# A change to a kernel

A Trainium2 kernel in Tile for eight cores. Each change is traced through the code before it is run; then its result is given, and at the end why.

## The inputs

From the reference program:

~~~python
kernel_name = 'mk_seq_postln_d1_jaxref_r8_cc7ee3'
~~~

The reference program's inputs, by name, type and shape, before any split over the cores:

~~~text
L0_attn_x: bfloat16 [4, 1024, 128]
L0_attn_Wq: bfloat16 [128, 128]
L0_attn_bq: bfloat16 [128]
L0_attn_Wk: bfloat16 [128, 128]
L0_attn_bk: bfloat16 [128]
L0_attn_Wv: bfloat16 [128, 128]
L0_attn_bv: bfloat16 [128]
L0_attn_Wo: bfloat16 [128, 128]
L0_attn_bo: bfloat16 [128]
L0_attn_phase_modulators: bfloat16 [16, 16]
L0_attn_interference_weights: bfloat16 [16]
L0_ffn_router_w: bfloat16 [128, 9]
L0_ffn_router_b: bfloat16 [9]
L0_ffn_w1: bfloat16 [8, 128, 512]
L0_ffn_w2: bfloat16 [8, 512, 128]
~~~

## The kernel

This version passes the check below. Parts that the changes do not touch are left out, as marked.

~~~python
import math
import ml_dtypes
import numpy as np
from concourse import bass, mybir
N_CORES = 8
H, W, D = 16, 16, 8
E_DIM = 128
SEQ, QN = 1024, 512
KT = SEQ // 128
QC = QN // 128
J = 3
NE, F = 8, 512
EPS = 1e-5
LOG2E = 1.0 / math.log(2.0)
T_SCALE = LOG2E / math.sqrt(D) * 256.0
MAGIC = 12582912.0
TWO_PI = 2.0 * math.pi
TWO_PI_HI = 6.28125
PI_HI = 3.140625
KERR = 2.7e-18 * 1000000.0
LIMIT = (100.0 * 256.0 / T_SCALE) ** 2
VS = 32 * H
BF = mybir.dt.bfloat16
# ... lines 24 to 27 left out
ALU = mybir.AluOpType
ACT = mybir.ActivationFunctionType
AX = mybir.AxisListType
NT = 2 * H
PA_BUFS, UD_BUFS, UP_BUFS, NZ_BUFS, NM_BUFS = 4, 6, 3, 12, 3
GROUPS = ((0, 8), (8, 16), (16, 24), (24, 28), (28, 30), (30, 32))
def grp(T):
    return next(g for g in GROUPS if g[0] <= T < g[1])
def n_chunks(g):
    return 2 if g[1] - g[0] == 8 else 4
def slots(T):
    n_act = 4 if T % 5 == 2 else 3
    gd = T % 4
    order = [(gd + k) % 4 for k in range(4)]
    lin = [(g, 0) for g in order] + [(g, 1) for g in order[:4 - n_act]]
    act = [(g, 1) for g in order[4 - n_act:]]
    if n_act == 3:
        a, b, c = order[1:]
        seq = [(gd, 0, 0), (a, 0, 0), (gd, 0, 1), (b, 0, 0), (c, 0, 0), (gd, 0, 2), (a, 0, 1), (gd, 1, 0), (b, 0, 1), (c, 0, 1),
               (gd, 1, 1), (a, 0, 2), (gd, 1, 2), (b, 0, 2), (c, 0, 2)]
    else:
        seq = [(g, 0, j) for j in range(J) for g in order]
    assert len(seq) == J * len(lin)
    return [(T, g, i, j) for g, i, j in seq], [(T, g, i, 0) for g, i in act]
def plan():
    STEP, DT, LAT = 0.265, 0.02, 0.25
    lin, act, need = [], [], {}
    for T in range(NT):
# ... lines 56 to 63 left out
    ops = []
    free = dict(PE=0.0, ACT=0.5, DVE=0.6, POOL=0.0)
    done = {}
    queue = {g: [] for g in range(4)}
    cur = {g: None for g in range(4)}
    bufs = dict(ACT=PA_BUFS, DVE=UD_BUFS, POOL=UP_BUFS)
    owner, sc_free, rel = {}, [0.0, 0.0], []
    score_n, evac_n, full_prev = 0, 0, False
    norm_q, rb_out, wo_q, wo_cnt = [], [], [], 0
    nz_free, nm_free = NZ_BUFS, NM_BUFS
    pre = dict(PE=[], ACT=[], DVE=[], POOL=[])
    for hv in range(2):
        pre["PE"].append((("vproj", hv), 1.7, 0.8 + 1.7 * hv, None, False))
    for hv, j in ((0, 0), (1, 0), (0, 1), (1, 1), (0, 2), (1, 2)):
        pre["DVE"].append((("vscale", hv, j), 1.15, 0.0, ("vproj", hv), False))
    for n in range(12):
        pre["PE"].append((("proj", n), 0.25, 6.0 + 1.2 * n, None, True))
        pre["ACT"].append((("hi", n), 0.5, 0.0, ("proj", n), False))
        if n < 9:
            pre["DVE"].append((("lo", n), 0.66, 0.0, ("hi", n), False))
        else:
            pre["PE"].append((("nrm", n), 0.3, 0.0, ("hi", n), False))
    for eng, key, dur, dep in (("DVE", ("chk", 0), 0.5, ("nrm", 11)), ("PE", ("chk", 1), 0.5, ("chk", 0)),
                               ("DVE", ("chk", 2), 0.7, ("chk", 1)), ("PE", ("chk", 3), 0.1, ("chk", 2)),
                               ("DVE", ("chk", 4), 0.3, ("chk", 3))):
        pre[eng].append((key, dur, 0.0, dep, False))
    nz_done, zc_done, norm_n = 0, 0, 0
    t = 0.0
    def have(key, lat=LAT):
        return key in done and done[key] + lat <= t
    def run(eng, dur, op, key=None):
        ops.append((t, len(ops), op))
        free[eng] = t + dur
        if key:
            done[key] = t + dur
    while wo_cnt < NT:
        for r in [r for r in rel if r[0] <= t]:
            rel.remove(r)
            bufs[r[1]] += 1
        for eng in pre:
            if free[eng] <= t and pre[eng]:
                key, dur, t0, dep, sc = pre[eng][0]
                if t >= t0 and (dep is None or have(dep)):
                    ok = [x for x in sc_free if x <= t] if sc else [0]
                    if ok:
                        if sc:
                            sc_free.remove(ok[0])
                        pre[eng].pop(0)
                        run(eng, dur, key, key)
                        if key[0] == "lo" or (key[0] == "hi" and key[1] >= 9):
# ... lines 114 to 135 left out
        if free["DVE"] <= t:
# ... lines 137 to 140 left out
            elif rb_out and have(("rb", rb_out[0])) and nm_free:
                T = rb_out.pop(0)
# ... lines 143 to 147 left out
        for eng, dur in (("DVE", 1.2), ("POOL", 3.65)):
# ... lines 149 to 157 left out
        if free["PE"] <= t:
# ... lines 159 to 171 left out
            elif norm_q and sc_ok and have(("recip", grp(norm_q[0])[0])) and (
                    len(rb_out) == 0 and (t - done.get(("norm", norm_q[0] - 1), 0) > 5 or nz_free < 3 or score_n == 4 * H)):
                T = norm_q.pop(0)
# ... lines 175 to 178 left out
            elif wo_q and have(("norm", wo_q[0])):
                T = wo_q.pop(0)
# ... lines 181 to 184 left out
            else:
                mms = []
                for g in range(4):
# ... lines 188 to 193 left out
                    if cur[g]:
                        k, kt = cur[g]
                        T = k[0]
# ... lines 197 to 217 left out
    ident = np.eye(128, dtype=np.float32)
    sel = np.zeros((128, 248), np.float32)
# ... lines 220 to 227 left out
    tab = np.concatenate([sel, blk, seliw.reshape(128, -1)], 1)
# ... lines 229 to 231 left out
def input_shard_spec():
    return {"L0_attn_x": (("core_a", "core_b"), None, None)}
def kernel(tc, ins, outs):
# ... lines 235 to 242 left out
    def row(name):
        return ins[name][:].rearrange("(o n) -> o n", o=1)
    half = nc.sync.partition_id() % 2
    with tc.sbuf_pool(name="const", bufs=1) as cp, \
# ... lines 247 to 249 left out
        wp = wp_cm.__enter__()
        sp_cm = tc.sbuf_pool(name="setup", bufs=1)
        sp = sp_cm.__enter__()
        xk = sp.tile([128, KT, E_DIM], BF, name="xk")
        ident = sp.tile([128, 128], BF, name="ident")
        pmb = sp.tile([128, W * H], BF, name="pmb")
        wraw = sp.tile([128, 3, 128], BF, name="wraw")
        braw = sp.tile([1, 3, 128], BF, name="braw")
        mask = cp.tile([128, 2], F32, name="mask")
        tab = sp.tile([128, tab_np.shape[1]], BF, name="tab")
        identf = cp.tile([128, 128], F32, name="identf")
        iw16 = sp.tile([16, 1], BF, name="iw16")
        bo = cp.tile([1, 128], BF, name="bo")
        xq = cp.tile([128, QC, E_DIM], BF, name="xq")
        rw = cp.tile([128, NE + 1], BF, name="rw")
        rb = cp.tile([1, NE + 1], BF, name="rb")
        nc.sync.dma_start(out=xk[:].rearrange("p (u c) e -> p u (c e)", u=2), in_=x[0].rearrange("(u p c) e -> p u (c e)", u=2, p=128))
        nc.scalar.dma_start(out=pmb[:], in_=ins["L0_attn_phase_modulators"][:, :].rearrange("w h -> (w h)").partition_broadcast(128))
        nc.sync.dma_start(out=ident[:], in_=ident_d[:, :])
        nc.scalar.dma_start(out=wraw[:, 0, :], in_=ins["L0_attn_Wq"][:, :])
        nc.sync.dma_start(out=wraw[:, 1, :], in_=ins["L0_attn_Wk"][:, :])
        nc.sync.dma_start(out=braw[:, 0, :], in_=row("L0_attn_bq"))
        nc.sync.dma_start(out=braw[:, 1, :], in_=row("L0_attn_bk"))
        nc.sync.dma_start(out=mask[:], in_=mask_d[:, :])
        nc.sync.dma_start(out=wraw[:, 2, :], in_=ins["L0_attn_Wv"][:, :])
        nc.sync.dma_start(out=braw[:, 2, :], in_=row("L0_attn_bv"))
        nc.sync.dma_start(out=tab[:], in_=tab_d[:, :])
        nc.sync.dma_start(out=identf[:], in_=identf_d[:, :])
        nc.sync.dma_start(out=iw16[:], in_=ins["L0_attn_interference_weights"][:].rearrange("(n o) -> n o", o=1))
        nc.sync.dma_start(out=bo[:], in_=row("L0_attn_bo"))
        nc.sync.dma_start(out=xq[:], in_=x[0, bass.ds(half * QN, QN), :].rearrange("(p c) e -> p c e", p=128))
        nc.sync.dma_start(out=rw[:], in_=ins["L0_ffn_router_w"][:, :])
        nc.sync.dma_start(out=rb[:], in_=row("L0_ffn_router_b"))
        woe = cp.tile([128, H, 128], BF, name="woe")
        wo_v = ins["L0_attn_Wo"][:, :].rearrange("(h d) e -> d h e", d=D)
        ENGINES = {mybir.EngineType.PE, mybir.EngineType.Activation, mybir.EngineType.DVE, mybir.EngineType.Pool}
        scratch = sp.tile([128, 1], F32, name="scratch")
        ones = cp.tile([1, 128], BF, name="ones")
        wpad = sp.tile([128, 2, 16, 4, 8], BF, name="wpad")
        bpad = sp.tile([1, 2, 16, 4, 8], BF, name="bpad")
        vst = cp.tile([128, J * KT * VS + 16], BF, name="vst")
        c2 = sp.tile([128, W * H], F32, name="c2")
        kk = sp.tile([128, W * H], F32, name="kk")
        cexp = cp.tile([128, W * H], F32, name="cexp")
        cdve = cp.tile([128, W * H], F32, name="cdve")
        xkT = sp.tile([128, SEQ], BF, name="xkT")
        bcol = cp.tile([128, 10], F32, name="bcol")
        mbc = cp.tile([128, 8], F32, name="mbc")
        QT = [cp.tile([128, QN], BF, name=f"QT{i}") for i in range(4)]
        KTt = [cp.tile([128, SEQ], BF, name=f"KT{i}") for i in range(4)]
        projs, his, sqs = {}, {}, {}
        half_pe = nc.tensor.partition_id() % 2
        xq_cols = xkT[:, bass.ds(half_pe * QN, QN)]
        def vblk(j, k0, k1, lo, hi):
            return vst[:, 16 + (j * KT + k0) * VS:16 + (j * KT + k1) * VS].rearrange("p (a m) -> p a m", m=32)[:, :, lo:hi]
        def wblk(n, i):
            return wpad[:, n, 4 * i:4 * i + 4].rearrange("p g r d -> p (g r d)")
        def pad_heads(eng, dst, src, n, h0, h1):
            eng.tensor_copy(dst[:, n, h0:h1], src[:, n, D * h0:D * h1].rearrange("p (h d) -> p h d", d=D).unsqueeze(2).to_broadcast([src.shape[0], h1 - h0, 4, D]))
        def emit_proj(n):
            if n < 9:
# ... lines 311 to 315 left out
            if n == 9:
                nps = pp.tile([128, 2], F32, name="nbp", tag="zc", bufs=1)
                for k in range(2):
                    nc.tensor.matmul(nps[:, k:k + 1], lhsT=braw[:, k, :], rhs=ones[:, 0:1], start=True, stop=True)
                nc.scalar.copy(bcol[:, 8:10], nps[:])
            projs[n] = pp.tile([128, 512], F32, name="pj", tag="sc", bufs=2)
            nc.tensor.matmul(projs[n][:], lhsT=w_, rhs=xq_cols if m == 0 else xkT[:, 512 * cc:512 * cc + 512], start=True, stop=True)
        def split_hi(ps, m, i):
            hi_t = sp.tile([128, 512], BF, name="hi_t", bufs=2)
            nc.scalar.activation(hi_t[:], ps, ACT.Identity, bias=mbc[:, 4 * m + i:4 * m + i + 1], scale=mask[:, m:m + 1])
            return hi_t
        def split_lo(dst, ps, hi_t, m, i):
            nc.vector.scalar_tensor_tensor(dst, ps, bcol[:, 4 * m + i:4 * m + i + 1], hi_t[:], op0=ALU.add, op1=ALU.add)
        def emit_hi(n):
            if n < 9:
                i, m = n // 3 + 1, min(n % 3, 1)
                his[n] = split_hi(projs[n][:], m, i)
            else:
                m = min(n - 9, 1)
                sqs[n] = sp.tile([128, 512], BF, name="sq", bufs=2)
                nc.scalar.activation(sqs[n][:], projs[n][:], ACT.Square, bias=bcol[:, 8 + m:9 + m])
        def emit_lo(n):
            i, m, cc = n // 3 + 1, min(n % 3, 1), max(n % 3 - 1, 0)
            dst = QT[i][:] if m == 0 else KTt[i][:, 512 * cc:512 * cc + 512]
            split_lo(dst, projs[n][:], his[n], m, i)
        with tc.manual_schedule(engines=ENGINES):
            nc.gpsimd.memset(vst[:, J * KT * VS:], 0.0)
            nc.gpsimd.memset(vst[:, 12 * VS:24 * VS].rearrange("p (a m) -> p a m", m=32)[:, :, 0:16], 0.0)
            pad_heads(nc.gpsimd, wpad, wraw, 0, 0, 4)
            pad_heads(nc.gpsimd, wpad, wraw, 1, 0, 4)
            for j in range(J):
                nc.gpsimd.memset(vblk(j, 0, KT, 8, 9), scales[j])
            for n in range(2):
                pad_heads(nc.gpsimd, wpad, wraw, n, 4, 16)
            nc.vector.memset(ones[:], 1.0)
            nc.vector.memset(scratch[:], 0.0)
            nc.scalar.activation(scratch[:], scratch[:], ACT.Sin)
            nc.vector.memset(vst[:, 0:12 * VS].rearrange("p (a m) -> p a m", m=32)[:, :, 0:16], 0.0)
            nc.vector.tensor_scalar(kk[:], pmb[:], 1.0 / math.pi, MAGIC, op0=ALU.mult, op1=ALU.add)
            nc.vector.tensor_scalar(kk[:], kk[:], MAGIC, None, op0=ALU.subtract)
            nc.vector.scalar_tensor_tensor(c2[:], kk[:], -PI_HI, pmb[:], op0=ALU.mult, op1=ALU.add)
            nc.vector.scalar_tensor_tensor(c2[:], kk[:], -(math.pi - PI_HI), c2[:], op0=ALU.mult, op1=ALU.add)
            nc.vector.tensor_scalar(c2[:], c2[:], 3.1415925, -3.1415925, op0=ALU.min, op1=ALU.max)
            for hv in range(2):
                tp = pp.tile([128, 512], BF, name="tp", tag="pv", bufs=2)
                for c in range(4):
                    nc.tensor.transpose(tp[:, 128 * c:128 * c + 128], xk[:, 4 * hv + c, :], ident[:])
                if hv == 1:
                    for n in range(2):
                        pad_heads(nc.vector, bpad, braw, n, 0, 16)
                (nc.scalar.copy if hv == 0 else nc.vector.tensor_copy)(xkT[:, 512 * hv:512 * hv + 512], tp[:])
            bps = pp.tile([128, 10], F32, name="bps", tag="wo", bufs=1)
            for n in range(2):
                for i in range(4):
                    nc.tensor.matmul(bps[:, 4 * n + i:4 * n + i + 1], lhsT=bpad[:, n, 4 * i:4 * i + 4].rearrange("p g r d -> p (g r d)"), rhs=ones[:, 0:1], start=True, stop=True)
            nc.vector.tensor_copy(bcol[:, 0:8], bps[:, 0:8])
            for n in range(2):
                nc.vector.tensor_scalar(mbc[:, 4 * n:4 * n + 4], bcol[:, 4 * n:4 * n + 4], mask[:, n:n + 1], None, op0=ALU.mult)
            nc.scalar.activation(c2[:], c2[:], ACT.Sin)
            blocks = []
            for m, cc, tag, bufs in ((0, 0, "zc", 1), (1, 0, "pv", 2), (1, 1, "pv", 2)):
                ps = pp.tile([128, 512], F32, name="pj0", tag=tag, bufs=bufs)
                nc.tensor.matmul(ps[:], lhsT=wblk(m, 0), rhs=xkT[:, 512 * cc:512 * cc + 512] if m else xq_cols, start=True, stop=True)
                blocks.append((KTt[0][:, 512 * cc:512 * cc + 512] if m else QT[0][:], ps, split_hi(ps[:], m, 0), m))
            nc.scalar.activation(scratch[:], scratch[:], ACT.Exp)
            nc.vector.tensor_tensor(c2[:], c2[:], c2[:], op=ALU.mult)
            for dst, ps, hi_t, m in blocks:
                split_lo(dst, ps[:], hi_t, m, 0)
            nc.vector.tensor_scalar(cdve[:], c2[:], -0.5, 0.5, op0=ALU.mult, op1=ALU.add)
            nc.vector.tensor_scalar(cexp[:], c2[:], -math.log(2.0) / 256.0, math.log(2.0) / 256.0, op0=ALU.mult, op1=ALU.add)
        vps = {}
        def emit_vproj(hv):
            vps[hv] = ps = pp.tile([128, 512], F32, name="pv0", tag="wo" if hv == 0 else "zc", bufs=1)
            for c in range(4):
                kt = 4 * hv + c
                nc.tensor.matmul(ps[:, 128 * c:128 * c + 128], lhsT=xkT[:, 128 * kt:128 * kt + 128], rhs=wraw[:, 2, :], start=True, stop=False)
                nc.tensor.matmul(ps[:, 128 * c:128 * c + 128], lhsT=ones[:], rhs=braw[:, 2, :], start=False, stop=True)
        def emit_vscale(hv, j):
            src = vps[hv][:].rearrange("p (a d) -> p a d", d=D)
            hi_v, lo_v = vblk(j, 4 * hv, 4 * hv + 4, 0, 7), vblk(j, 4 * hv, 4 * hv + 4, 9, 16)
            nc.vector.tensor_scalar(vblk(j, 4 * hv, 4 * hv + 4, 0, 8), src, scales[j], None, op0=ALU.mult)
            nc.vector.scalar_tensor_tensor(lo_v, src[:, :, 0:7], scales[j], hi_v, op0=ALU.mult, op1=ALU.subtract)
        sel = cp.tile([128, 248], F32R, name="sel")
        selb = cp.tile([128, 16, 128], F32R, name="selb")
        iwc = cp.tile([128, 2], F32, name="iwc")
        rwf = cp.tile([128, NE + 1], F32, name="rwf")
        flag = cp.tile([1, 1], I32, name="flag")
        chk = {}
        def emit_nrm(n):
            if n == 9:
                chk["np"] = pp.tile([128, KT + QC, H], F32, name="nps", tag="zc", bufs=1)
            for c in range(4):
                nc.tensor.matmul(chk["np"][:, 4 * (n - 9) + c, :], lhsT=sqs[n][:, 128 * c:128 * c + 128], rhs=tab[:, 248:264], start=True, stop=True)
        def emit_chk(k):
            if k == 0:
                chk["nm"] = sp.tile([128, 2, H], F32, name="nm")
                for n, (a, b) in enumerate(((0, QC), (QC, QC + KT))):
                    nc.vector.tensor_reduce(chk["nm"][:, n, :], chk["np"][:, a:b, :].rearrange("p c h -> p h c"), axis=AX.X, op=ALU.max)
            elif k == 1:
                chk["nmp"] = pp.tile([16, 2, 128], F32, name="nmp", tag="zc", bufs=1)
                for n in range(2):
                    nc.tensor.transpose(chk["nmp"][:, n, :], chk["nm"][:, n, :], identf[:])
            elif k == 2:
                nmx = sp.tile([16, 2], F32, name="nmx")
                chk["pr"] = sp.tile([16, 1], F32, name="nprod")
                nc.vector.tensor_reduce(nmx[:], chk["nmp"][:], axis=AX.X, op=ALU.max)
                nc.vector.tensor_tensor(chk["pr"][:], nmx[:, 0:1], nmx[:, 1:2], op=ALU.mult)
            elif k == 3:
                chk["pt"] = pp.tile([1, 16], F32, name="npt", tag="zc", bufs=1)
                nc.tensor.transpose(chk["pt"][:], chk["pr"][:], identf[0:16, 0:16])
                chk["iw"] = pp.tile([128, 2], F32, name="iwp", tag="zc", bufs=1)
                for par in range(2):
                    nc.tensor.matmul(chk["iw"][:, par:par + 1], lhsT=tab[0:16, 264 + 128 * par:392 + 128 * par], rhs=iw16[:], start=True, stop=True)
            else:
                nmax = sp.tile([1, 1], F32, name="nmax")
                nc.vector.tensor_reduce(nmax[:], chk["pt"][:], axis=AX.X, op=ALU.max)
                nc.vector.tensor_scalar(flag[:], nmax[:], LIMIT, None, op0=ALU.is_le)
                nc.vector.tensor_scalar(flag[:], flag[:], -1.0, 1.0, op0=ALU.mult, op1=ALU.add)
                nc.vector.tensor_copy(iwc[:], chk["iw"][:])
                nc.gpsimd.tensor_copy(sel[:], tab[:, 0:248])
                nc.gpsimd.tensor_copy(selb[:].rearrange("p v (s m) -> p (v s) m", m=16), ident[:].unsqueeze(2).to_broadcast([128, 128, 16]))
                nc.gpsimd.memset(woe[:], 0.0)
                nc.gpsimd.tensor_copy(rwf[:], rw[:])
                for s in range(8):
                    nc.sync.dma_start(out=woe[16 * s:16 * s + 8, :, :], in_=wo_v)
                    nc.sync.dma_start(out=woe[16 * s + 9:16 * s + 16, :, :], in_=wo_v[0:7])
        t16s, scs, tiles, pvs, nzs, zcs, rs, rbps, nms = {}, {}, {}, {}, {}, {}, {}, {}, {}
        pools = {}
        def col_of(T, g, i):
            w, h = 4 * (2 * (T % 2) + i) + g, T // 2
            return slice(w * H + h, w * H + h + 1)
        def emit_score(h, c):
            i, g = h // 4, h % 4
            if c == 0:
                t16s[h] = tp16.tile([128, SEQ * QN // 128], I16, name="t16", bufs=2)
            ps = scs[h, c] = pp.tile([128, 1024], F32, name="sc", tag="sc", bufs=2)
            for b in range(2):
                kt = 2 * c + b
                nc.tensor.matmul(ps[:, 512 * b:512 * b + 512], lhsT=KTt[i][32 * g:32 * g + 24, 128 * kt:128 * kt + 128],
                                 rhs=QT[i][32 * g:32 * g + 24, :], start=True, stop=True)
        def emit_evac(h, c):
            nc.scalar.activation(t16s[h][:, 1024 * c:1024 * c + 1024], scs[h, c][:], ACT.Copy, scale=T_SCALE)
        def emit_act_exp(key):
            T, g, i, j = key
            tiles[key] = pt = wp.tile([128, SEQ * QN // 128], BF, name="pa", bufs=PA_BUFS)
            nc.scalar.activation(pt[:], t16s[T // 2][:], ACT.Exp, scale=cexp[:, col_of(T, g, i)])
        def emit_lin_exp(key, on_pool):
            T, g, i, j = key
            if on_pool:
                ut = wp.tile([128, SEQ * QN // 128], I16, name="up", bufs=UP_BUFS)
            else:
                ut = wp.tile([128, SEQ * QN // 128], I16, name="ud", bufs=UD_BUFS)
            tiles[key] = ut.bitcast(BF)
            (nc.gpsimd if on_pool else nc.vector).tensor_scalar(
                ut[:], t16s[T // 2][:], cdve[:, col_of(T, g, i)], 16256.0 + 128.0 * shifts[j], op0=ALU.mult, op1=ALU.add)
        def emit_pv(mms):
            for (T, g, i, j), kt, first, last in mms:
                if T not in pvs:
                    pvs[T] = pp.tile([128, QN], F32, name="pv", tag="pv", bufs=2)
                base = (j * KT + kt) * VS + 32 * (T // 2) + (16 if i == 0 else 0)
                nc.tensor.matmul(pvs[T][32 * g:32 * g + 32, :], lhsT=vst[:, base:base + 32],
                                 rhs=tiles[T, g, i, j][:, 512 * kt:512 * kt + 512], start=first, stop=last)
        def emit_nz(T):
            if T == 0:
                sp_cm.__exit__(None, None, None)
                pools["cm"] = tc.sbuf_pool(name="norm", bufs=1, reuse_waits="tile")
                pools["nz"] = pools["cm"].__enter__()
            nzs[T] = pools["nz"].tile([128, QN], F32R, name="nz", bufs=NZ_BUFS)
            nc.scalar.copy(nzs[T][:], pvs[T][:])
        def emit_zc(T):
            a, b = grp(T)
            n, nch = b - a, n_chunks((a, b))
            cw, rows = QN // nch, 128 // nch
            if T == a:
                zcs[a] = pp.tile([128, cw], F32, name="zc", tag="zc", bufs=1)
            offs = [rows * c + 8 * tl for c in range(nch) for tl in range(T - a, rows // 8, n)]
            for k, off in enumerate(offs):
                c = off // rows
                nc.tensor.matmul(zcs[a][:], lhsT=sel[:, 120 - off:248 - off], rhs=nzs[T][:, cw * c:cw * c + cw],
                                 start=(T == a and k == 0), stop=(T == b - 1 and k == len(offs) - 1))
        def emit_recip(a):
            cw = QN // n_chunks(grp(a))
            rs[a] = pools["nz"].tile([128, cw], F32R, name="r", bufs=2)
            with nc.allow_low_precision(reason="float32r holds what the matmul reads"):
                nc.vector.reciprocal(rs[a][:], zcs[a][:])
        def emit_rb(T):
            a, b = grp(T)
            nch = n_chunks((a, b))
            cw, rows = QN // nch, 128 // nch
            rbps[T] = pp.tile([128, QN], F32, name="rbp", tag="sc", bufs=2)
            for c in range(nch):
                nc.tensor.matmul(rbps[T][:, cw * c:cw * c + cw], lhsT=selb[:, rows * c // 8 + T - a, :], rhs=rs[a][:], start=True, stop=True)
        def emit_norm(T):
            nms[T] = pools["nz"].tile([128, QN], BF, name="nm", bufs=NM_BUFS)
            nc.vector.scalar_tensor_tensor(nms[T][:], nzs[T][:].bitcast(F32), iwc[:, T % 2:T % 2 + 1], rbps[T][:], op0=ALU.mult, op1=ALU.mult)
        def emit_wo(T, last):
            if "wo" not in pools:
                pools["wo"] = pp.tile([128, QC, E_DIM], F32, name="wo", tag="wo", bufs=1)
                for c in range(QC):
                    nc.tensor.matmul(pools["wo"][:, c, :], lhsT=ones[:], rhs=bo[:], start=(c == 0), stop=False)
            wo = pools["wo"]
            for c in range(QC):
                nc.tensor.matmul(wo[:, c, :], lhsT=nms[T][:, 128 * c:128 * c + 128], rhs=woe[:, T // 2, :],
                                 start=False, stop=last and c == QC - 1)
# ... lines 520 to 522 left out
        res = cp.tile([128, QC, E_DIM], F32, name="res")
# ... lines 524 to 526 left out
        w1 = tp16.tile([128, NE, F], BF, name="w1", tag="t16", bufs=2)
        w2 = tp16.tile([128, NE, 4, E_DIM], BF, name="w2", tag="t16", bufs=2)
# ... lines 529 to 535 left out
        with tc.If(unsafe, preferred_fallthrough_block=False):
            with tc.sbuf_pool(name="redo", bufs=1) as fp:
                att = fp.tile([128, H, QC, D], F32, name="att")
                iwr = fp.tile([128, W], BF, name="iwr")
                iwf = fp.tile([128, W], F32, name="iwf")
                wof = fp.tile([128, E_DIM], BF, name="wof")
                bof = fp.tile([128, E_DIM], BF, name="bof")
# ... lines 543 to 552 left out
                with tc.For_i(0, H * QC, 1) as n:
                    qh = fp.tile([24, 128], BF, name="qh")
                    kh = fp.tile([24, SEQ], BF, name="kh")
                    nc.sync.dma_start(out=qh[:], in_=qd[bass.ds(n * 32, 24), :])
                    nc.sync.dma_start(out=kh[:], in_=kd[bass.ds((n // QC) * 32, 24), :])
                    acc = fp.tile([128, SEQ], F32, name="facc")
                    s0 = fp.tile([128, SEQ], F32, name="fs0")
                    sps = pp.tile([128, 1024], F32, name="fsc", tag="sc", bufs=2)
# ... lines 561 to 564 left out
                    with tc.For_i(0, W, 1) as w:
                        s_ = fp.tile([128, SEQ], F32, name="fs")
                        z_ = fp.tile([128, SEQ], F32, name="fz")
                        n_ = fp.tile([128, SEQ], F32, name="fn")
                        cw = fp.tile([128, 1], F32, name="fcw")
                        nmx_ = fp.tile([128, 1], F32, name="fm")
                        sm_ = fp.tile([128, 1], F32, name="fsum")
# ... lines 572 to 589 left out
                    op_ = pp.tile([128, D], F32, name="fo", tag="zc", bufs=1)
                    pt_ = fp.tile([128, SEQ], BF, name="fp")
                    for hv in range(2):
                        tps = pp.tile([128, 512], F32, name="ft", tag="pv", bufs=2)
# ... lines 594 to 600 left out
                tps = pp.tile([128, 512], F32, name="ft2", tag="pv", bufs=2)
                fat = fp.tile([128, 512], BF, name="fat")
                attc = fp.tile([128, QC, E_DIM], F32, name="attc")
                nc.vector.tensor_copy(attc[:].rearrange("p c (h d) -> p c h d", h=H), att[:].rearrange("p h c d -> p c h d"))
                for c in range(QC):
                    nc.tensor.transpose(tps[:, 128 * c:128 * c + 128], attc[:, c, :], identf[:])
                nc.vector.tensor_copy(fat[:], tps[:])
                rps = pp.tile([128, QC, E_DIM], F32, name="fr", tag="zc", bufs=1)
                for c in range(QC):
                    nc.tensor.matmul(rps[:, c, :], lhsT=fat[:, 128 * c:128 * c + 128], rhs=wof[:], start=True, stop=True)
                nc.vector.tensor_tensor(res[:], xq[:], bof[:].unsqueeze(1).to_broadcast([128, QC, E_DIM]), op=ALU.add)
                nc.vector.tensor_tensor(res[:], res[:], rps[:], op=ALU.add)
        with tc.sbuf_pool(name="tail", bufs=1, reuse_waits="tile") as wp:
            st = wp.tile([128, 2, QC, 6], F32, name="st")
            mv = wp.tile([128, 2, QC, 2], F32, name="mv")
            std = wp.tile([128, 2, QC], F32, name="std")
            rstd = wp.tile([128, 2, QC], F32, name="rstd")
            mhalf = wp.tile([128, QC], F32, name="mhalf")
            epst = wp.tile([128, 1], F32, name="epst")
            onesf = wp.tile([1, 128], F32, name="onesf")
            rbf = wp.tile([1, NE + 1], F32, name="rbf")
            dummy = wp.tile([1, 1], F32, name="dummy")
            x1 = wp.tile([128, QC, E_DIM], F32, name="x1")
            x1T = wp.tile([128, QN], BF, name="x1T")
            x1Tf = wp.tile([128, QN], F32, name="x1Tf")
            pr = wp.tile([128, QC, NE + 1], F32, name="pr")
            den = wp.tile([128, QC, NE + 1], F32, name="den")
            sm = wp.tile([128, QC], F32, name="sm")
            top = wp.tile([128, QC, 8], F32, name="top")
            lgs = wp.tile([128, QC, NE + 1], F32, name="lgs")
            rest = wp.tile([128, QC, NE + 1], F32, name="rest")
            gate = wp.tile([128, QC, NE + 1], F32, name="gate")
            gx = wp.tile([128, QC], F32, name="gx")
            acc = wp.tile([128, QC, E_DIM], F32, name="acc")
            mine = wp.tile([128, 2, 2 * E_DIM], BF, name="mine")
            every = wp.tile([128, 2, N_CORES, 2 * E_DIM], BF, name="every")
            hps, hts, yps = {}, {}, {}
            def layernorm(n, dst, src, c0, c1, on_pool=False):
                for c in range(c0, c1):
                    nc.vector.bn_stats(st[:, n, c, :], src[:, c, :])
                for c in range(c0, c1):
                    nc.vector.bn_aggr(mv[:, n, c, :], st[:, n, c, :])
                if on_pool:
                    nc.gpsimd.tensor_scalar(std[:, n, c0:c1], mv[:, n, c0:c1, 1], EPS, 1.0, op0=ALU.add, op1=ALU.mult)
                    nc.gpsimd.tensor_tensor(rstd[:, n, c0:c1], std[:, n, c0:c1], mhalf[:, c0:c1], op=ALU.pow)
                else:
                    nc.scalar.activation(std[:, n, c0:c1], mv[:, n, c0:c1, 1], ACT.Sqrt, bias=epst[:])
                    nc.vector.reciprocal(rstd[:, n, c0:c1], std[:, n, c0:c1])
                for c in range(c0, c1):
                    nc.vector.tensor_scalar(dst(c), src[:, c, :], mv[:, n, c, 0:1], rstd[:, n, c:c + 1], op0=ALU.subtract, op1=ALU.mult)
            def touch(func):
                nc.scalar.activation(dummy[:], dummy[:], func)
            def transposes(v):
                tps = pp.tile([128, 256], F32, name="tpf", tag="pv", bufs=2)
                for c in range(2):
                    nc.tensor.transpose(tps[:, 128 * c:128 * c + 128], x1[:, 2 * v + c, :], identf[:])
                nc.scalar.copy(x1T[:, 256 * v:256 * v + 256], tps[:])
                nc.vector.tensor_copy(x1Tf[:, 256 * v:256 * v + 256], tps[:])
            def ffn_up(v, e):
                hps[v, e] = pp.tile([128, 1024], F32, name="hp", tag="sc", bufs=2)
                for f in range(4):
                    nc.tensor.matmul(hps[v, e][:, 256 * f:256 * f + 256], lhsT=w1[:, e, 128 * f:128 * f + 128], rhs=x1T[:, 256 * v:256 * v + 256], start=True, stop=True)
            def ffn_gelu(v, e):
                hts[v, e] = wp.tile([128, 4, 256], BF, name="hT", bufs=4)
                nc.scalar.activation(hts[v, e][:].rearrange("p f n -> p (f n)"), hps[v, e][:], ACT.Gelu)
            def ffn_down(v, e):
                yps[v, e] = pp.tile([128, 2, E_DIM], F32, name="yp", tag=("pv", "pv", "wo")[e % 3], bufs=(2, 2, 1)[e % 3])
                for c in range(2):
                    for f in range(4):
                        nc.tensor.matmul(yps[v, e][:, c, :], lhsT=hts[v, e][:, f, 128 * c:128 * c + 128], rhs=w2[:, e, f, :], start=(f == 0), stop=(f == 3))
            def ffn_acc(v, e):
                for c in range(2 * v, 2 * v + 2):
                    nc.vector.scalar_tensor_tensor(acc[:, c, :], yps[v, e][:, c - 2 * v, :], gate[:, c, e:e + 1], acc[:, c, :], op0=ALU.mult, op1=ALU.add)
            def wide(t):
                return t.unsqueeze(2).to_broadcast([128, QC, NE + 1])
            with tc.manual_schedule(engines={mybir.EngineType.PE, mybir.EngineType.Activation, mybir.EngineType.DVE}):
                nc.vector.memset(epst[:], EPS)
                nc.vector.memset(dummy[:], 1.0)
                nc.gpsimd.memset(onesf[:], 1.0)
                nc.gpsimd.memset(mhalf[:], -0.5)
                nc.gpsimd.tensor_copy(rbf[:], rb[:])
                touch(ACT.Sqrt)
                lg = pp.tile([128, QC, NE + 1], F32, name="lg", tag="zc", bufs=1)
                for c in range(QC):
                    nc.tensor.matmul(lg[:, c, :], lhsT=onesf[:], rhs=rbf[:], start=(c == 0), stop=False)
                layernorm(0, lambda c: x1[:, c, :], res, 0, QC)
                touch(ACT.Gelu)
                transposes(0)
# ... lines 689 to 691 left out
                ffn_up(0, 1)
                ffn_gelu(0, 1)
                for c in range(QC):
                    nc.tensor.matmul(lg[:, c, :], lhsT=x1Tf[:, 128 * c:128 * c + 128], rhs=rwf[:], start=False, stop=(c == QC - 1))
                nc.vector.tensor_copy(lgs[:], lg[:])
                for c in range(QC):
                    nc.vector.max(out=top[:, c, :], in_=lgs[:, c, :])
                nc.vector.tensor_tensor(pr[:], lgs[:], wide(top[:, :, 0]), op=ALU.subtract)
                nc.scalar.activation(pr[:], pr[:], ACT.Tanh, scale=0.5)
                nc.vector.memset(top[:, :, 2:8], 3.0e38)
                for c in range(QC):
                    nc.vector.match_replace(out=rest[:, c, :], in_to_replace=top[:, c, :], in_values=lgs[:, c, :], imm_value=-3.0e38)
                nc.vector.tensor_tensor(rest[:], rest[:], lgs[:], op=ALU.is_equal)
                nc.vector.tensor_scalar(rest[:], rest[:], -1.0, 1.0, op0=ALU.mult, op1=ALU.add)
                nc.vector.tensor_scalar(den[:], pr[:], -1.0, 1.0, op0=ALU.mult, op1=ALU.add)
                nc.vector.reciprocal(den[:], den[:])
                nc.vector.scalar_tensor_tensor(pr[:], pr[:], 1.0, den[:], op0=ALU.add, op1=ALU.mult)
                nc.vector.tensor_reduce(sm[:], pr[:], axis=AX.X, op=ALU.add)
                nc.vector.tensor_tensor(pr[:], pr[:], rest[:], op=ALU.mult)
                nc.vector.reciprocal(sm[:], sm[:])
                nc.vector.tensor_tensor(gate[:], pr[:], wide(sm[:]), op=ALU.mult)
                nc.vector.tensor_scalar(gx[:], gate[:, :, NE], 1.0, None, op0=ALU.add)
                for c in range(QC):
                    nc.vector.tensor_scalar(acc[:, c, :], x1[:, c, :], gx[:, c:c + 1], None, op0=ALU.mult)
                steps = [(v, e) for v in range(2) for e in range(NE)]
                for k, (v, e) in enumerate(steps):
                    if 2 <= k + 1 < len(steps):
# ... lines 719 to 735 left out
~~~

## The check

Each version is built for the chip and then run in the instruction-level simulator with its race detector on. The run must end, and the outputs must be finite and agree with the reference within bounds. A version can fail by a data race, a semaphore race, a deadlock, NaN or inf, wrong values, a read of memory that it has not written, or a refusal by the build. The simulator fills memory that was never written with NaN and refuses most reads of bytes that still belong to an earlier tile. Tile gives a tile its slot at its first write; tiles of one tag take their slots in the order in which the code first writes them, while other ready work may be reordered; a deadlock over slots is found when the kernel is built. The race detector takes semaphore waits and drains, with what follows from them, as order. Queue order serves between TensorE's matmuls and transposes, except in the row-tile case below; on another engine it does not order a compute instruction's write after an earlier compute instruction's read, whatever the distance. It also counts as data races, when nothing orders them, two engines on one PSUM bank and 32-partition quadrant, reads included; two matmuls from different row tiles of one tiling mode into one bank and quadrant; and two Pool instructions in which different Q7 cores both read or both write the same 16 partitions, the cores being counted from each operand's start partition. A wait on an engine's compute instruction covers its earlier compute instructions. Most reads of SBUF or PSUM bytes last written under another tensor's name are refused, padding included.

## Change 1, to the kernel above

~~~diff
--- before.py
+++ after.py
@@ -30,7 +30,7 @@
 AX = mybir.AxisListType
 NT = 2 * H
 PA_BUFS, UD_BUFS, UP_BUFS, NZ_BUFS, NM_BUFS = 4, 6, 3, 12, 3
-GROUPS = ((0, 8), (8, 16), (16, 24), (24, 28), (28, 30), (30, 32))
+GROUPS = ((0, 8), (8, 16), (16, 24), (24, 28), (28, 30), (30, 31), (31, 32))
 def grp(T):
     return next(g for g in GROUPS if g[0] <= T < g[1])
 def n_chunks(g):
@@ -76,17 +76,15 @@
         pre["PE"].append((("vproj", hv), 1.7, 0.8 + 1.7 * hv, None, False))
     for hv, j in ((0, 0), (1, 0), (0, 1), (1, 1), (0, 2), (1, 2)):
         pre["DVE"].append((("vscale", hv, j), 1.15, 0.0, ("vproj", hv), False))
-    for n in range(12):
-        pre["PE"].append((("proj", n), 0.25, 6.0 + 1.2 * n, None, True))
+    for k, n in enumerate((9, 10, 11, 0, 1, 2, 3, 4, 5, 6, 7, 8)):
+        pre["PE"].append((("proj", n), 0.25, 4.0 + 1.2 * k, None, True))
         pre["ACT"].append((("hi", n), 0.5, 0.0, ("proj", n), False))
         if n < 9:
             pre["DVE"].append((("lo", n), 0.66, 0.0, ("hi", n), False))
         else:
-            pre["PE"].append((("nrm", n), 0.3, 0.0, ("hi", n), False))
-    for eng, key, dur, dep in (("DVE", ("chk", 0), 0.5, ("nrm", 11)), ("PE", ("chk", 1), 0.5, ("chk", 0)),
-                               ("DVE", ("chk", 2), 0.7, ("chk", 1)), ("PE", ("chk", 3), 0.1, ("chk", 2)),
-                               ("DVE", ("chk", 4), 0.3, ("chk", 3))):
-        pre[eng].append((key, dur, 0.0, dep, False))
+            pre["PE"].append((("nrm", n), 0.15, 0.0, ("hi", n), False))
+        if n < 5:
+            pre["PE" if n % 2 else "DVE"].append((("chk", n), 0.5, 0.0, ("chk", n - 1) if n else ("nrm", 11), False))
     nz_done, zc_done, norm_n = 0, 0, 0
     t = 0.0
     def have(key, lat=LAT):
@@ -284,6 +282,9 @@
         wo_v = ins["L0_attn_Wo"][:, :].rearrange("(h d) e -> d h e", d=D)
         ENGINES = {mybir.EngineType.PE, mybir.EngineType.Activation, mybir.EngineType.DVE, mybir.EngineType.Pool}
         scratch = sp.tile([128, 1], F32, name="scratch")
+        sel = cp.tile([128, 248], F32R, name="sel")
+        selb = cp.tile([128, 16, 128], F32R, name="selb")
+        fill = cp.tile([1, 2, 128], BF, name="fill")
         ones = cp.tile([1, 128], BF, name="ones")
         wpad = sp.tile([128, 2, 16, 4, 8], BF, name="wpad")
         bpad = sp.tile([1, 2, 16, 4, 8], BF, name="bpad")
@@ -338,7 +339,14 @@
             i, m, cc = n // 3 + 1, min(n % 3, 1), max(n % 3 - 1, 0)
             dst = QT[i][:] if m == 0 else KTt[i][:, 512 * cc:512 * cc + 512]
             split_lo(dst, projs[n][:], his[n], m, i)
+        warm = cp.tile([128, 512], BF, name="warm")
+        def keep_busy(n, tag, bufs):
+            ps = pp.tile([128, 512], F32, name="warmp", tag=tag, bufs=bufs)
+            for _ in range(n):
+                nc.tensor.matmul(ps[:], lhsT=warm[:, 0:128], rhs=warm[:], start=True, stop=True)
         with tc.manual_schedule(engines=ENGINES):
+            nc.vector.memset(warm[:], 0.0)
+            keep_busy(8, "zc", 1)
             nc.gpsimd.memset(vst[:, J * KT * VS:], 0.0)
             nc.gpsimd.memset(vst[:, 12 * VS:24 * VS].rearrange("p (a m) -> p a m", m=32)[:, :, 0:16], 0.0)
             pad_heads(nc.gpsimd, wpad, wraw, 0, 0, 4)
@@ -347,6 +355,12 @@
                 nc.gpsimd.memset(vblk(j, 0, KT, 8, 9), scales[j])
             for n in range(2):
                 pad_heads(nc.gpsimd, wpad, wraw, n, 4, 16)
+            nc.gpsimd.tensor_copy(selb[:].rearrange("p v (s m) -> p (v s) m", m=16), ident[:].unsqueeze(2).to_broadcast([128, 128, 16]))
+            nc.gpsimd.tensor_copy(sel[:], tab[:, 0:248])
+            nc.gpsimd.memset(fill[:], 1.0)
+            for n in range(2):
+                nc.gpsimd.memset(fill[:, n, :].rearrange("p (c r) -> p c r", c=4)[:, :, 0:8 * n + 8], 0.0)
+            nc.gpsimd.memset(woe[:], 0.0)
             nc.vector.memset(ones[:], 1.0)
             nc.vector.memset(scratch[:], 0.0)
             nc.scalar.activation(scratch[:], scratch[:], ACT.Sin)
@@ -383,6 +397,9 @@
                 split_lo(dst, ps[:], hi_t, m, 0)
             nc.vector.tensor_scalar(cdve[:], c2[:], -0.5, 0.5, op0=ALU.mult, op1=ALU.add)
             nc.vector.tensor_scalar(cexp[:], c2[:], -math.log(2.0) / 256.0, math.log(2.0) / 256.0, op0=ALU.mult, op1=ALU.add)
+        for s in range(8):
+            nc.sync.dma_start(out=woe[16 * s:16 * s + 8, :, :], in_=wo_v)
+            nc.sync.dma_start(out=woe[16 * s + 9:16 * s + 16, :, :], in_=wo_v[0:7])
         vps = {}
         def emit_vproj(hv):
             vps[hv] = ps = pp.tile([128, 512], F32, name="pv0", tag="wo" if hv == 0 else "zc", bufs=1)
@@ -395,10 +412,7 @@
             hi_v, lo_v = vblk(j, 4 * hv, 4 * hv + 4, 0, 7), vblk(j, 4 * hv, 4 * hv + 4, 9, 16)
             nc.vector.tensor_scalar(vblk(j, 4 * hv, 4 * hv + 4, 0, 8), src, scales[j], None, op0=ALU.mult)
             nc.vector.scalar_tensor_tensor(lo_v, src[:, :, 0:7], scales[j], hi_v, op0=ALU.mult, op1=ALU.subtract)
-        sel = cp.tile([128, 248], F32R, name="sel")
-        selb = cp.tile([128, 16, 128], F32R, name="selb")
         iwc = cp.tile([128, 2], F32, name="iwc")
-        rwf = cp.tile([128, NE + 1], F32, name="rwf")
         flag = cp.tile([1, 1], I32, name="flag")
         chk = {}
         def emit_nrm(n):
@@ -421,24 +435,17 @@
                 nc.vector.tensor_reduce(nmx[:], chk["nmp"][:], axis=AX.X, op=ALU.max)
                 nc.vector.tensor_tensor(chk["pr"][:], nmx[:, 0:1], nmx[:, 1:2], op=ALU.mult)
             elif k == 3:
-                chk["pt"] = pp.tile([1, 16], F32, name="npt", tag="zc", bufs=1)
-                nc.tensor.transpose(chk["pt"][:], chk["pr"][:], identf[0:16, 0:16])
-                chk["iw"] = pp.tile([128, 2], F32, name="iwp", tag="zc", bufs=1)
+                npt = pp.tile([128, 18], F32, name="npt", tag="zc", bufs=1)
+                chk["pt"], chk["iw"] = npt[0:1, 0:16], npt[:, 16:18]
+                nc.tensor.transpose(chk["pt"], chk["pr"][:], identf[0:16, 0:16])
                 for par in range(2):
                     nc.tensor.matmul(chk["iw"][:, par:par + 1], lhsT=tab[0:16, 264 + 128 * par:392 + 128 * par], rhs=iw16[:], start=True, stop=True)
             else:
                 nmax = sp.tile([1, 1], F32, name="nmax")
-                nc.vector.tensor_reduce(nmax[:], chk["pt"][:], axis=AX.X, op=ALU.max)
+                nc.vector.tensor_reduce(nmax[:], chk["pt"], axis=AX.X, op=ALU.max)
                 nc.vector.tensor_scalar(flag[:], nmax[:], LIMIT, None, op0=ALU.is_le)
                 nc.vector.tensor_scalar(flag[:], flag[:], -1.0, 1.0, op0=ALU.mult, op1=ALU.add)
-                nc.vector.tensor_copy(iwc[:], chk["iw"][:])
-                nc.gpsimd.tensor_copy(sel[:], tab[:, 0:248])
-                nc.gpsimd.tensor_copy(selb[:].rearrange("p v (s m) -> p (v s) m", m=16), ident[:].unsqueeze(2).to_broadcast([128, 128, 16]))
-                nc.gpsimd.memset(woe[:], 0.0)
-                nc.gpsimd.tensor_copy(rwf[:], rw[:])
-                for s in range(8):
-                    nc.sync.dma_start(out=woe[16 * s:16 * s + 8, :, :], in_=wo_v)
-                    nc.sync.dma_start(out=woe[16 * s + 9:16 * s + 16, :, :], in_=wo_v[0:7])
+                nc.vector.tensor_copy(iwc[:], chk["iw"])
         t16s, scs, tiles, pvs, nzs, zcs, rs, rbps, nms = {}, {}, {}, {}, {}, {}, {}, {}, {}
         pools = {}
         def col_of(T, g, i):
@@ -488,11 +495,12 @@
             cw, rows = QN // nch, 128 // nch
             if T == a:
                 zcs[a] = pp.tile([128, cw], F32, name="zc", tag="zc", bufs=1)
-            offs = [rows * c + 8 * tl for c in range(nch) for tl in range(T - a, rows // 8, n)]
-            for k, off in enumerate(offs):
-                c = off // rows
+                if 8 * n < rows:
+                    nc.tensor.matmul(zcs[a][:], lhsT=fill[:, n - 1, :], rhs=ones[:], start=True, stop=False)
+            for c in range(nch):
+                off = rows * c + 8 * (T - a)
                 nc.tensor.matmul(zcs[a][:], lhsT=sel[:, 120 - off:248 - off], rhs=nzs[T][:, cw * c:cw * c + cw],
-                                 start=(T == a and k == 0), stop=(T == b - 1 and k == len(offs) - 1))
+                                 start=(T == a and c == 0 and 8 * n == rows), stop=(T == b - 1 and c == nch - 1))
         def emit_recip(a):
             cw = QN // n_chunks(grp(a))
             rs[a] = pools["nz"].tile([128, cw], F32R, name="r", bufs=2)
@@ -617,12 +625,10 @@
             rstd = wp.tile([128, 2, QC], F32, name="rstd")
             mhalf = wp.tile([128, QC], F32, name="mhalf")
             epst = wp.tile([128, 1], F32, name="epst")
-            onesf = wp.tile([1, 128], F32, name="onesf")
-            rbf = wp.tile([1, NE + 1], F32, name="rbf")
             dummy = wp.tile([1, 1], F32, name="dummy")
             x1 = wp.tile([128, QC, E_DIM], F32, name="x1")
             x1T = wp.tile([128, QN], BF, name="x1T")
-            x1Tf = wp.tile([128, QN], F32, name="x1Tf")
+            x1L = wp.tile([128, QN], BF, name="x1L")
             pr = wp.tile([128, QC, NE + 1], F32, name="pr")
             den = wp.tile([128, QC, NE + 1], F32, name="den")
             sm = wp.tile([128, QC], F32, name="sm")
@@ -655,7 +661,7 @@
                 for c in range(2):
                     nc.tensor.transpose(tps[:, 128 * c:128 * c + 128], x1[:, 2 * v + c, :], identf[:])
                 nc.scalar.copy(x1T[:, 256 * v:256 * v + 256], tps[:])
-                nc.vector.tensor_copy(x1Tf[:, 256 * v:256 * v + 256], tps[:])
+                nc.vector.tensor_tensor(x1L[:, 256 * v:256 * v + 256], tps[:], x1T[:, 256 * v:256 * v + 256], op=ALU.subtract)
             def ffn_up(v, e):
                 hps[v, e] = pp.tile([128, 1024], F32, name="hp", tag="sc", bufs=2)
                 for f in range(4):
@@ -676,13 +682,12 @@
             with tc.manual_schedule(engines={mybir.EngineType.PE, mybir.EngineType.Activation, mybir.EngineType.DVE}):
                 nc.vector.memset(epst[:], EPS)
                 nc.vector.memset(dummy[:], 1.0)
-                nc.gpsimd.memset(onesf[:], 1.0)
                 nc.gpsimd.memset(mhalf[:], -0.5)
-                nc.gpsimd.tensor_copy(rbf[:], rb[:])
                 touch(ACT.Sqrt)
                 lg = pp.tile([128, QC, NE + 1], F32, name="lg", tag="zc", bufs=1)
                 for c in range(QC):
-                    nc.tensor.matmul(lg[:, c, :], lhsT=onesf[:], rhs=rbf[:], start=(c == 0), stop=False)
+                    nc.tensor.matmul(lg[:, c, :], lhsT=ones[:], rhs=rb[:], start=(c == 0), stop=False)
+                keep_busy(18, "pv", 2)
                 layernorm(0, lambda c: x1[:, c, :], res, 0, QC)
                 touch(ACT.Gelu)
                 transposes(0)
@@ -692,7 +697,8 @@
                 ffn_up(0, 1)
                 ffn_gelu(0, 1)
                 for c in range(QC):
-                    nc.tensor.matmul(lg[:, c, :], lhsT=x1Tf[:, 128 * c:128 * c + 128], rhs=rwf[:], start=False, stop=(c == QC - 1))
+                    for k, part in enumerate((x1T, x1L)):
+                        nc.tensor.matmul(lg[:, c, :], lhsT=part[:, 128 * c:128 * c + 128], rhs=rw[:], start=False, stop=(c == QC - 1 and k == 1))
                 nc.vector.tensor_copy(lgs[:], lg[:])
                 for c in range(QC):
                     nc.vector.max(out=top[:, c, :], in_=lgs[:, c, :])
~~~

### Trace

1. Hunks in order.
 - `GROUPS`: the last pair splits into (30,31) and (31,32).
 - `plan`: `proj` 9 to 11 go first, from t=4.0; `chk` 0 to 4 are interleaved with `proj` 0 to 4.
 - `sel` and `selb` are declared earlier in `cp`; `fill` [1,2,128] and `warm` [128,512] are new.
 - `keep_busy` writes a PSUM tile `warmp`, on tag zc first and on pv in the tail.
 - Pool builds `selb`, `sel`, `fill` and the zero of `woe` inside the setup block; the `woe` DMAs follow that block.
 - `rwf` goes. `npt` [128,18] on tag zc replaces two tiles.
 - `emit_zc`: a `fill` matmul replaces the repeated rows.
 - Tail: `x1Tf`, `onesf` and `rbf` go; `x1L` comes; the logits use `ones`, `rb`, `rw` and two bf16 parts.

2. Groups. For (30,31), n=1, nch=4, cw=128 and rows=32. `8 * n < rows` gives 8<32, so `fill[:, 0, :]` is used. For (28,30), 16<32 gives index 1. For (24,28), 32==32: no fill. For n=8, rows=64=8*8: no fill. Index n-1 is therefore only 0 or 1, inside `fill`.

3. Are all 128 rows of `zcs[a]` finite and nonzero before the reciprocal? `fill` is 1.0, then rows 0 to 8n+7 of each 32-row block are zeroed. The matmul with `ones` [1,128] covers 128 partitions by 128 columns with `start=True`. At T=30, off=0, 32, 64, 96; at T=29 (a=28), off=8, 40, 72, 104. Those are exactly the zeroed rows, and `sel[:, 120 - off:248 - off]` stays in 248 columns (16 to 144 for 104). Unused rows hold 1. `emit_rb` takes `selb` index 4c+T-a, which is the same row divided by 8. The sums match.

4. Start flags. In fill groups the fill matmul starts and no sel matmul does; in the others T==a, c==0 starts over all 128 rows. Later chunks accumulate in the same columns. All are TensorE instructions in order. K=1 against K=128 are not two row tiles of one tiling mode. The stop flag falls at c=3 of T=b-1.

5. Could tags zc or r form a cycle with one-T groups? r has two slots, so `r`(31) needs the reads of `r`(28), which are `rb`(28) and `rb`(29). The norms are issued one at a time, because an `rb` needs `len(rb_out) == 0`, and after `score_n == 4 * H` they run without the 5 µs spacing. A T takes about 24 matmul steps of 0.265, so T=31 arrives long after norm 29. The condition on a new zc group lies in left-out lines; the printed text shows no special case by group size.

6. Moved `proj` 9. `nbp` (tag zc, bufs=1) now comes near t=4.7, before some `vscale`(1,j) that read `pv0` in the same slot. Planned DVE times: (0,0) at about 3.25, (1,0) at about 4.95, then back to back until (1,2) at about 9.6 to 10.7. So TensorE waits at `nbp` for DVE. Does DVE have anything before `vscale`(1,2) that needs TensorE work after `nbp`?
 The candidate is a linear exp needing `t16s[0]`. That needs four score chunks, and tag sc has two slots. Two chunks can be issued before t=0.8; then vproj fills TensorE to about 4.7, and `pre` is served before scores, so chunks 2 and 3 follow `nbp`. The exp is thus not ready before 4.9, and from there `pre` takes DVE at every free moment until about 10.7. All vscales precede every exp on DVE, and they read only vproj output, `vst` and constants. There is a stall but no cycle. The old `pt` and `iw` pair also had a slot wait met by a reader later in the code.

7. ACT behind `nbp`: `nc.scalar.copy(bcol[:, 8:10], nps[:])` holds ACT until that wait ends. The vscales do not need ACT. `proj` 9 takes an sc slot freed by an evac issued earlier. Closed.

8. New `pre` order. PE: proj9, nrm9, proj10, nrm10, proj11, nrm11, proj0, proj1, chk1, proj2, proj3, chk3. DVE: lo0, chk0, lo1, lo2, chk2, lo3, lo4, chk4. chk0 needs nrm11, and lo0 needs proj0, which is ahead of chk1. `proj` 2 needs the sc slot from lo0. Each dependency lies earlier. zc tiles run nbp, nps, nmp, npt, each read before the next is needed. The last `proj` is at 4+13.2=17.2, earlier than the old 19.2 plus checks, so the close of `sp` in `emit_nz(0)` moves no nearer to a setup use. Heads 4 and up need `QT[1]` only much later, so the delay of proj0 from 6.0 to 7.6 is harmless.

9. `npt`: the transpose writes partition 0, columns 0 to 15; the iw matmuls write columns 16 and 17. By the Trainium skill on PSUM, a starting matmul clears bits in the bank and not data, so the transposed values stay. Could the DVE read of `chk["pt"]` meet the iw matmuls on that bank? Both are one tile and one bank, and same-bank pairs of two engines in a tensor are serialised, with the matmuls earlier in the code. All start at row 0.

10. Pool work: `selb` reads `ident`, `sel` reads `tab`; both come by DMA in `sp` and are tracked. `fill` memsets overlap on partition 0; they are tracked writes too, and the same Q7 core serves both. `woe` is zeroed, then the DMAs overwrite it as tracked writes; its first reader is `emit_wo`. Nothing in Pool's added lines waits on TensorE.

11. `warm` is written by DVE before the matmuls. `warmp` [128,512] F32 is one bank and is never read; the next tile in its slot is written by TensorE, in order. In the tail it takes one of two pv slots, and the two `tpf` tiles rotate after it. Bank count: sc 4, pv 2, wo 1, zc 1.

12. SBUF, bytes per partition.
 - const from the printed tiles, padded to 32: 58112, `fill` 512 and `warm` 1024 included.
 - t16: 2×8192=16384.
 - pa, ud, up: 13×8192=106496.
 - norm: 24576+2048+3072=29696.
 - Total 210688, against about 208 KiB. It fits with about 2,100 left, unless left-out lines hold more. `sp` is about 18 KB, less than norm. The tail shrinks.

13. Tail. `x1L` is the PSUM transpose minus `x1T`: one PSUM input, one SBUF input, and reading `x1T` orders DVE after ACT's read of that bank. `x1T` plus `x1L` keeps about 16 bits; `rw` was bf16 already, so its products lose nothing more. `ones` and `rb` are both bf16 with K=1. The lg start stays at c==0, and the intervening matmuls use another bank. Whether `transposes(1)` stands in left-out lines cannot be seen, but `x1Tf` needed it at the same point.

14. Weighing. No certain fault appears. The riskiest new access is the first write of `nbp` while `pv0` still has readers; it closes because the vscales precede every exp on DVE. Next come the space margin and unseen plan lines for one-T groups. The forecast is a pass.

Verdict before the run: it passes the check (chance of passing: 80 in 100).

### Result

The version passed the check.

## Why change 1 passed

A near version deadlocked:

~~~text
concourse.bass_interp.DeadlockException: Deadlock detected!
Tile iwp_553 (needed by I-554, InstMatmult from kernel.py::442) is waiting for a slot of tag 'zc' of pool 'ps' (bufs=1); all of that tag's slots are held by npt_551.
Tile up_621 (needed by I-622, InstTensorScalarPtr from kernel.py::476) is waiting for a slot of tag 'up' (without tag= or offset=, a tile's tag is its name) of pool 'work' (bufs=3); all of that tag's slots are held by up_458, up_515, up_563.
If the tiles on a line above must be live at the same time, raise bufs= for their tag or give some of them another tag.
[cut]
~~~

From that version to this one:

~~~diff
--- before.py
+++ after.py
@@ -436,15 +436,15 @@
                 nc.vector.tensor_tensor(chk["pr"][:], nmx[:, 0:1], nmx[:, 1:2], op=ALU.mult)
             elif k == 3:
-                chk["pt"] = pp.tile([1, 16], F32, name="npt", tag="zc", bufs=1)
-                nc.tensor.transpose(chk["pt"][:], chk["pr"][:], identf[0:16, 0:16])
-                chk["iw"] = pp.tile([128, 2], F32, name="iwp", tag="zc", bufs=1)
+                npt = pp.tile([128, 18], F32, name="npt", tag="zc", bufs=1)
+                chk["pt"], chk["iw"] = npt[0:1, 0:16], npt[:, 16:18]
+                nc.tensor.transpose(chk["pt"], chk["pr"][:], identf[0:16, 0:16])
                 for par in range(2):
                     nc.tensor.matmul(chk["iw"][:, par:par + 1], lhsT=tab[0:16, 264 + 128 * par:392 + 128 * par], rhs=iw16[:], start=True, stop=True)
             else:
                 nmax = sp.tile([1, 1], F32, name="nmax")
-                nc.vector.tensor_reduce(nmax[:], chk["pt"][:], axis=AX.X, op=ALU.max)
+                nc.vector.tensor_reduce(nmax[:], chk["pt"], axis=AX.X, op=ALU.max)
                 nc.vector.tensor_scalar(flag[:], nmax[:], LIMIT, None, op0=ALU.is_le)
                 nc.vector.tensor_scalar(flag[:], flag[:], -1.0, 1.0, op0=ALU.mult, op1=ALU.add)
-                nc.vector.tensor_copy(iwc[:], chk["iw"][:])
+                nc.vector.tensor_copy(iwc[:], chk["iw"])
         t16s, scs, tiles, pvs, nzs, zcs, rs, rbps, nms = {}, {}, {}, {}, {}, {}, {}, {}, {}
         pools = {}
~~~

The likeliest break was the pair of `zc` tiles in `chk` 3. The near version wrote `npt` and then `iwp` under one tag with `bufs=1`, while the only reader of `npt`, the `tensor_reduce` on `chk["pt"]`, stands in `chk` 4. Its message shows this: `iwp_553`, needed by I-554, a matmul, waits while `npt_551` holds the slot.

TensorE then stands still until DVE reaches `chk` 4, and every later PV matmul stands behind it. `up_621` finds all three `up` slots held, likely waiting for those matmuls. The printed plan closes the cycle: on DVE `lo` 4 is queued ahead of `chk` 4 and needs `proj` 4 through `hi` 4, while on TensorE `proj` 4 is queued behind `chk` 3 and so behind `iwp`. The message is cut, and the part shown does not name that link.

Here `npt = pp.tile([128, 18], ...)` holds both results: columns 0 to 15 and 16 to 17. `chk` 3 takes one slot and TensorE waits for no reader inside it. The matmuls' start clears bits, not data (Trainium skill, PSUM), so the transposed values stay.

The rule, from the message and code: with one slot, a second tile must not be written before the first one's reader unless everything ahead of that reader can finish. The old kernel had the same pair; its protection was likely the position of the checks, after all `proj`.

On a chip. No chip run of this version is shown, and a pass in the simulator leaves that open.

The trace in hindsight. The deciding point is only partly reached: steps 8 and 9 count `npt` as one `zc` tile and clear its bank use, but step 14 names `nbp` as riskiest and never says that the merge removes a slot wait. Step 6 saw that the old pair "had a slot wait met by a reader later in the code" and went no further. Step 8 ends its TensorE order at chk3 and so misses that proj4 follows it while lo4 stands ahead of chk4, which is the cycle that two tiles would have closed.

Step 5 is false: "A T takes about 24 matmul steps". 18 tiles (15 linear, 3 ACT) times 8 over 4 column groups averages 36; with `n_act` 4, 16 tiles give 32. The conclusion survives. Step 4's stop at c=3 holds only for groups with four chunks; the groups of eight have two chunks and stop at c=1.

The total of 210688 bytes recounts correctly, with about 2,100 left. Steps 5 and 6 lean on left-out plan lines, step 13 on left-out tail lines. The pass settles the `nbp` stall, the space and the one-T groups for this build.

To carry over. When checks that use a one-slot PSUM tag are moved in among running work, look for two tiles of that tag written before the first one's reader, and ask what stands ahead of that reader on its engine.
